# A change to a kernel

A Trainium2 kernel in Tile for eight cores. Each change is traced through the code before it is run; then its result is given, and at the end why.

## The inputs

From the reference program:

~~~python
kernel_name = 'mk_adj_resnorm_d1_adj_r2_6d6bda'
_drawn_inputs = setup_float32
def setup_float32(seed: int=0):
    np.random.seed(seed)
    _w = jnp.asarray
    def _rec_inputs():
        import jax
        import jax.numpy as jnp
        _gk = jax.random.key(0)
        x = -0.003407 + 1.001 * jax.random.normal(jax.random.fold_in(_gk, 1), (1354, 128), jnp.float32)
        _w = (1.0 + jnp.arange(1354, dtype=jnp.float32)) ** (-0.5)
        _w = _w / _w.mean()
        _pij = jnp.clip(0.0014771 * _w[:, None] * _w[None, :], 0.0, 1.0)
        _a = jax.random.uniform(jax.random.fold_in(_gk, 2), (1354, 1354)) < _pij
        _a = jnp.logical_or(_a, jnp.swapaxes(_a, -1, -2))
        _a = jnp.logical_or(_a, jnp.eye(1354, dtype=bool))
        _af = _a.astype(jnp.float32)
        _af = _af * jax.random.uniform(jax.random.fold_in(_gk, 3), (1354, 1354), jnp.float32, 0.05, 1)
        adj = _af
        return (x, adj)
    x, adj = _rec_inputs()
    def _L0_gnn_setup():
        import jax, jax.numpy as jnp
        import numpy as np
        LN_EPS = 1e-05
        key = jax.random.key(0)
        ks = jax.random.split(key, 6)
        N, D = (512, 128)
        return {'node_feats': jax.random.normal(ks[0], (N, D), dtype=jnp.float32), 'adj': jax.random.uniform(ks[1], (N, N), dtype=jnp.float32), 'msg_w': jax.random.normal(ks[2], (D, 2 * D), dtype=jnp.float32) * 0.05, 'msg_b': jax.random.normal(ks[3], (D,), dtype=jnp.float32) * 0.05, 'upd_w': jax.random.normal(ks[4], (D, 2 * D), dtype=jnp.float32) * 0.05, 'upd_b': jax.random.normal(ks[5], (D,), dtype=jnp.float32) * 0.05, 'ln_w': jnp.ones((D,), dtype=jnp.float32), 'ln_b': jnp.zeros((D,), dtype=jnp.float32)}
    _L0_gnn_all = _L0_gnn_setup()
    _L0_gnn_in = {k: v for k, v in _L0_gnn_all.items() if k in ('msg_w', 'msg_b', 'upd_w', 'upd_b', 'ln_w', 'ln_b')}
    del _L0_gnn_all
    return {'x': x, 'adj': adj, 'L0_gnn_msg_w': _L0_gnn_in['msg_w'], 'L0_gnn_msg_b': _L0_gnn_in['msg_b'], 'L0_gnn_upd_w': _L0_gnn_in['upd_w'], 'L0_gnn_upd_b': _L0_gnn_in['upd_b'], 'L0_gnn_ln_w': _L0_gnn_in['ln_w'], 'L0_gnn_ln_b': _L0_gnn_in['ln_b']}
def setup_float32(seed=0):
    import zlib
    import numpy as np
    out = dict(_drawn_inputs(seed))
    spreads = {'L0_gnn_ln_w': (1.0, 0.2), 'L0_gnn_ln_b': (0.0, 0.1)}
    factors = {'L0_gnn_msg_b': 3.884, 'L0_gnn_upd_b': 2.909}
    for name, (base, spread) in spreads.items():
        noise = np.random.default_rng([zlib.crc32(name.encode()), seed]).standard_normal(out[name].shape)
        drawn = base * np.exp(spread * noise) if base else spread * noise
        out[name] = jnp.asarray(drawn.astype(out[name].dtype))
    for name, factor in factors.items():
        out[name] = (out[name] * factor).astype(out[name].dtype)
    return out
def setup_inputs():
    return {k: jnp.asarray(v).astype(jnp.bfloat16) for k, v in setup_float32(0).items()}
~~~

## The kernel

This version passes the check below.

~~~python
import concourse.bass as bass
import concourse.tile as tile
from concourse import mybir
dt = mybir.dt
AF = mybir.ActivationFunctionType
ALU = mybir.AluOpType
BF, F32 = dt.bfloat16, dt.float32
N, D = 1354, 128
NP = 89
NR = 2 * NP
SP = (128, NR - 128)
PX = NR // 2 - (NR - 128)
BW = 125
NB = 11
UN = 25
ROT = 75
WRAP = NB * BW
TW = WRAP + ROT
SOFF = TW
CH = [(0, 450), (450, 950), (950, 1354)]
BLK = [(0, 3), (3, 7), (7, 11)]
SEG = (7, 3, 4)
NC = 8 * sum(SEG)
NBR = 2
NBM = 4
NBT = NBR + NBM
NA = 2045
NBL = 2 * NBT * 128
def input_shard_spec():
    return {}
def kernel(tc, ins, outs):
    nc = tc.nc
    x, adj = ins["x"], ins["adj"]
    msg_w, msg_b = ins["L0_gnn_msg_w"], ins["L0_gnn_msg_b"]
    upd_w, upd_b = ins["L0_gnn_upd_w"], ins["L0_gnn_upd_b"]
    ln_w, ln_b = ins["L0_gnn_ln_w"], ins["L0_gnn_ln_b"]
    out = outs[0]
    with tc.manual_schedule(), tc.sbuf_pool(name="sb", bufs=1) as sb, tc.psum_pool(name="pt", bufs=3) as pt, tc.psum_pool(name="pm", bufs=1) as pm, tc.psum_pool(name="pd", bufs=3) as pdp:
        def st(name, shape, d):
            return sb.tile(shape, d, name=name)
        adjr = st("adjr", [NP, 2, TW], BF)
        key = st("key", [128, 2 * NB, NP], F32)
        xs = st("xs", [128, 2, D], BF)
        xf = st("xf", [128, 2, D], F32)
        xb = st("xb", [128, 2, D], F32)
        aggd = st("aggd", [128, NR], BF)
        xall = st("xall", [123, 11, D], BF)
        xl = st("xl", [1, D], BF)
        wm = st("wm", [128, 2 * D], BF)
        wu = st("wu", [128, 2 * D], BF)
        mb = st("mb", [128, 1], BF)
        ub = st("ub", [1, D], BF)
        lnw = st("lnw", [128, D], BF)
        lnb = st("lnb", [128, D], BF)
        nc.scalar.preload_act_table(AF.Gelu)
        xp = x[0:1353, :].rearrange("(p b) f -> p b f", b=11)
        nc.scalar.dma_start(out=xall[0:123, 0:6, :], in_=xp[:, 0:6])
        nc.scalar.dma_start(out=xall[0:123, 6:11, :], in_=xp[:, 6:11])
        pid = nc.sync.partition_id()
        def rows(t, p0, p1):
            return x[0:1344, :].rearrange("(p t c) n -> c t p n", t=2, c=8)[bass.ds(pid, 1), t, p0:p1, :].rearrange("o p n -> (o p) n")
        def tail(src):
            return src[1344:1354, :].rearrange("(t j) n -> j t n", t=2)
        nc.scalar.dma_start(out=adjr[84:89, :, 0:N], in_=tail(adj))
        am = adj[0:1344, :].rearrange("(p t c) n -> c p t n", t=2, c=8)
        for c0, c1 in CH:
            nc.sync.dma_start(out=adjr[0:84, :, c0:c1], in_=am[bass.ds(pid, 1), :, :, c0:c1].rearrange("o p t n -> (o p) t n"))
        for sl, src in ((0, rows(1, 0, 84)), (NP, rows(0, 0, PX)), (128, rows(0, PX, 84)), (84, x[1349:1354, :]), (NP + 84, x[1344:1349, :])):
            nc.sync.dma_start(out=xs[sl % 128:sl % 128 + src.shape[0], sl // 128, :], in_=src)
        nc.sync.dma_start(out=wu[:], in_=upd_w[:, :])
        nc.sync.dma_start(out=ub[:], in_=upd_b.rearrange("(o f) -> o f", o=1))
        nc.sync.dma_start(out=lnb[:], in_=ln_b.rearrange("(o f) -> o f", o=1).broadcast_to([128, D]))
        nc.sync.dma_start(out=lnw[:], in_=ln_w.rearrange("(o f) -> o f", o=1).broadcast_to([128, D]))
        ident = st("ident", [128, 128], BF)
        ii = st("ii", [128, 128], dt.int32)
        nc.gpsimd.iota(ii[:], [[-1, 128]], base=0, channel_multiplier=1)
        key16 = key[:].bitcast(dt.uint16).rearrange("p b (r two) -> p b r two", two=2)
        keybf = key[:].bitcast(BF).rearrange("p b (r two) -> p b r two", two=2)
        def codes(ci):
            b0, b1 = BLK[ci]
            nb = b1 - b0
            for t in range(2):
                at = 2 * b0 + t * nb
                nc.gpsimd.iota(key16[:, at:at + nb, :, 0], [[256 * BW // UN, nb], [1, NP]], base=256 * ((BW * b0 + ROT * t) // UN) + NP * (1 - t), channel_multiplier=0, allow_small_or_imprecise_dtypes=True)
        pi = st("pi", [128, 2], dt.int32)
        nc.gpsimd.iota(pi[:], [[0, 2]], base=0, channel_multiplier=1)
        pcA = st("pcA", [128, 8, 8], F32)
        nc.gpsimd.iota(pcA[:], [[16, 8], [0, 8]], base=0, channel_multiplier=0, allow_small_or_imprecise_dtypes=True)
        pcB = st("pcB", [128, 4, 2, NBM], F32)
        nc.gpsimd.iota(pcB[:], [[0, 4], [16, 2], [0, NBM]], base=0, channel_multiplier=0, allow_small_or_imprecise_dtypes=True)
        codes(0)
        nc.gpsimd.dma_start(out=wm[:], in_=msg_w[:, :])
        nc.gpsimd.dma_start(out=xl[:], in_=x[1353:1354, :])
        nc.gpsimd.dma_start(out=mb[:], in_=msg_b.rearrange("(p o) -> p o", o=1))
        codes(1)
        codes(2)
        nc.gpsimd.tensor_copy(adjr[:, 1, WRAP:TW], adjr[:, 1, 0:ROT])
        iro = st("iro", [128, NR], BF)
        nc.gpsimd.iota(iro[:], [[1, NR]], base=0, channel_multiplier=0, allow_small_or_imprecise_dtypes=True)
        low = st("low", [NP, N], BF)
        adj16 = adjr[:].bitcast(dt.uint16)
        nc.gpsimd.tensor_tensor(low[:].bitcast(dt.uint16), adj16[:, 0, 0:N], adj16[:, 1, 0:N], ALU.max)
        wz = st("wz", [128, 512], BF)
        nc.vector.memset(wz[:], 0.0)
        nc.vector.memset(adjr[:, :, N:WRAP], 0.0)
        nc.vector.memset(aggd[:], 0.0)
        quad = st("quad", [128, 1], F32)
        for q in range(4):
            nc.vector.memset(quad[32 * q:32 * q + 32, :], 16384.0 * q)
        ones_r = st("ones_r", [1, 128], BF)
        nc.vector.memset(ones_r[:], 1.0)
        eps = st("eps", [128, 1], F32)
        nc.vector.memset(eps[:], 1e-5)
        topA = st("topA", [128, 8], F32)
        nc.vector.memset(topA[:], 0.0)
        rest = st("rest", [BW, NC], F32)
        rest2 = st("rest2", [BW, NC], F32)
        left = st("left", [128, 4], F32)
        nc.vector.memset(left[:], 0.0)
        ones_c = st("ones_c", [128, 1], BF)
        nc.vector.memset(ones_c[:], 1.0)
        r16 = st("r16", [128, 16], F32)
        nc.vector.memset(r16[96:128, :], 0.0)
        tab = st("tab", [128, TW + NR], BF)
        dT, sT = tab[:, 0:TW], tab[:, SOFF:SOFF + NR]
        nc.vector.memset(tab[:, N:WRAP], 0.0)
        gA = st("gA", [128, 2048], BF)
        nc.vector.memset(gA[:, NA:], 0.0)
        idxA = st("idxA", [128, 128], dt.uint16)
        idxB = st("idxB", [128, 2 * NBT * 8], dt.uint16)
        nc.vector.tensor_scalar(ident[:], ii[:], 0.0, None, ALU.is_equal)
        sel = st("sel", [128, 8, 8, 16], BF)
        nc.vector.tensor_copy(sel[:], ident[:].rearrange("p (g b) -> p g b", b=16).unsqueeze(2).broadcast_to([128, 8, 8, 16]))
        p16 = st("p16", [128, 1], F32)
        nc.vector.tensor_scalar(pi[:, 1:2], pi[:, 0:1], 15, None, ALU.bitwise_and)
        nc.vector.tensor_copy(p16[:], pi[:, 1:2])
        nc.vector.tensor_scalar(pcA[:], pcA[:], p16[:, 0:1], None, ALU.add)
        nc.vector.tensor_scalar(pcB[:], pcB[:], p16[:, 0:1], None, ALU.add)
        cand = st("cand", [BW, NC // 8, 8], F32)
        wT = st("wT", [128, 4, 128], BF)
        wsT, wdT, uxT, uaT = (wT[:, k, :] for k in range(4))
        xT = st("xT", [128, 128, 11], BF)
        xTf = xT[:].rearrange("d p b -> d (p b)")
        xrT = st("xrT", [128, NR], BF)
        def turned():
            return pt.tile([128, 512], F32, name="ps")[:].bitcast(BF).rearrange("p (b f) -> p b f", f=128)
        def spin(n, w=512):
            junk = pdp.tile([128, 512], F32, name="pd")
            for _ in range(n):
                nc.tensor.matmul(junk[:, 0:w], lhsT=wz[:, 0:128], rhs=wz[:, 0:w], start=True, stop=True)
        spin(5)
        def turn_x(b0, b1, copy):
            pxb = pdp.tile([128, 512], F32, name="pd")
            pxa = pxb[:].bitcast(BF).rearrange("p (b f) -> p b f", f=128)
            for b in range(b0, b1):
                nc.tensor.transpose(pxa[:, b - b0, 0:123], xall[:, b, :], ident[0:123, 0:123])
            copy(xT[:, 0:123, b0:b1].rearrange("d p b -> d b p"), pxa[:, 0:b1 - b0, 0:123])
        turn_x(0, 6, nc.scalar.copy)
        turn_x(6, 11, nc.vector.tensor_copy)
        for ci, (b0, b1) in enumerate(BLK):
            nb = b1 - b0
            for t in range(2):
                at = 2 * b0 + t * nb
                ps = turned()
                for k in range(nb):
                    lo = (b0 + k) * BW + ROT * t
                    nc.tensor.transpose(ps[0:BW, k, 0:NP], adjr[:, t, lo:lo + BW], ident[0:NP, 0:NP])
                nc.scalar.copy(keybf[0:BW, at:at + nb, :, 1], ps[0:BW, 0:nb, 0:NP])
            if ci == 1:
                pwm = turned()
                for k in range(2):
                    nc.tensor.transpose(pwm[:, k, :], wm[:, k * 128:k * 128 + 128], ident[:])
                nc.tensor.transpose(pwm[:, 2, 0:1], xl[:], ident[0:1, 0:1])
                nc.scalar.copy(wT[:, 0:2, :], pwm[:, 0:2, :])
                nc.scalar.copy(xT[:, 123, 0:1], pwm[:, 2, 0:1])
            ks = key[0:BW, 2 * b0:2 * b1, :].rearrange("p b r -> p (b r)")
            for q in range(SEG[ci]):
                nc.vector.max(cand[:, sum(SEG[0:ci]) + q, :], ks[:, q::SEG[ci]])
        for c0 in range(0, N, 512):
            n = min(512, N - c0)
            pd = pdp.tile([128, 512], F32, name="pd")
            nc.tensor.matmul(pd[:, 0:n], lhsT=wdT, rhs=xTf[:, c0:c0 + n], start=True, stop=True)
            nc.scalar.copy(dT[:, c0:c0 + n], pd[:, 0:n])
            if c0 == 0:
                nc.gpsimd.tensor_copy(dT[:, WRAP:TW], dT[:, 0:ROT])
        pw4 = turned()
        pwx = pw4[:].rearrange("p b f -> p (b f)")
        for t, n in enumerate(SP):
            nc.tensor.transpose(pwx[:, 128 * t:128 * t + n], xs[0:n, t, :], ident[0:n, 0:n])
        for k in range(2):
            nc.tensor.transpose(pw4[:, 2 + k, :], wu[:, k * 128:k * 128 + 128], ident[:])
        nc.scalar.copy(xrT[:], pwx[:, 0:NR])
        spin(4)
        psd = pdp.tile([128, 512], F32, name="pd")
        nc.tensor.matmul(psd[:, 0:NR], lhsT=wsT, rhs=xrT[:], start=True, stop=True)
        spin(1, 256)
        nc.scalar.activation(sT, psd[:, 0:NR], AF.Identity, bias=mb[:, 0:1])
        psi = pm.tile([128, 512], F32, name="psi")
        agg = psi[:, 256:256 + NR]
        psn = pm.tile([128, 2, D], F32, name="psn")
        def wrapped(fld, nf, nk, c0):
            ps = psi[:, c0:c0 + nf * 8 * nk].rearrange("p (f g k) -> p f g k", f=nf, g=8)
            for g in range(8):
                nc.tensor.matmul(ps[:, :, g, :], lhsT=sel[:, g].rearrange('p a b -> p (a b)'), rhs=fld, start=(g == 0), stop=(g == 7), skip_group_check=True)
            return ps
        def update(t, lhsT, rhs, start=False, stop=False):
            nc.tensor.matmul(psn[0:SP[t], t, :], lhsT=lhsT, rhs=rhs, start=start, stop=stop, skip_group_check=True)
        def base():
            for t, n in enumerate(SP):
                update(t, xrT[:, 128 * t:128 * t + n], uxT, start=t == 0)
                update(t, ones_r[:, 0:n], ub[:])
        def onehot(keys, fld, k, tag):
            W = st(f"W{tag}{k}", [128, NR], BF)
            nc.vector.tensor_scalar(W[:], iro[:], fld[:, 0, k:k + 1], keys.bitcast(BF)[:, 2 * k + 1:2 * k + 2], ALU.is_equal, ALU.mult)
            return W
        def onehot_act(k):
            away = st(f"away{k}", [128, NR], BF)
            W = st(f"WA{k}", [128, NR], BF)
            nc.scalar.activation(away[:], iro[:], AF.Abs, bias=nslot[:, k:k + 1])
            nc.scalar.activation(W[:], away[:], AF.Relu, scale=nval[:, k:k + 1], bias=val[:, k:k + 1])
            return W
        candf = cand[:].rearrange("p a b -> p (a b)")
        nc.vector.max(topA[0:BW, :], candf)
        fldA = st("fldA", [128, 2, 8], BF)
        byA = topA[:].bitcast(dt.uint8).rearrange("p (k f) -> p f k", f=4)
        nc.vector.tensor_copy(fldA[:], byA[:, 0:2, :])
        val, nval, nslot = (st(k, [128, 8], F32) for k in ("val", "nval", "nslot"))
        nc.gpsimd.tensor_copy(val[:], topA[:].bitcast(BF).rearrange("p (k two) -> p k two", two=2)[:, :, 1])
        nc.gpsimd.tensor_scalar(nval[:], val[:], -1.0, None, ALU.mult)
        nc.gpsimd.tensor_scalar(nslot[:], fldA[:, 0, :], -1.0, None, ALU.mult)
        psiA = wrapped(fldA[:], 2, 8, 0)
        nc.vector.match_replace(rest[:], topA[0:BW, :], candf, 0.0)
        nc.vector.max(r16[0:BW, 0:8], rest[:])
        nc.vector.scalar_tensor_tensor(idxA[:, 0:64].rearrange("p (k g) -> p g k", g=8), psiA[:, 1], float(UN), pcA[:], ALU.mult, ALU.add)
        nc.vector.tensor_scalar(idxA[:, 64:128].rearrange("p (k g) -> p g k", g=8), psiA[:, 0], float(SOFF), None, ALU.add)
        nc.scalar.copy(wT[:, 2:4, :], pw4[:, 2:4, :])
        nc.gpsimd.indirect_copy(gA[:, 0:NA], tab[:], idxA[:], i_know_this_is_slow=True)
        spin(3)
        fldR = st("fldR", [128, 2, NBR], BF)
        byR = r16[:].bitcast(dt.uint8).rearrange("p (k f) -> p f k", f=4)
        nc.vector.match_replace(rest2[:], r16[0:BW, 0:8], rest[:], 0.0)
        nc.vector.tensor_copy(fldR[:], byR[:, 0:2, 0:NBR])
        psiR = wrapped(fldR[:], 2, NBR, 128)
        spin(1)
        base()
        spin(3)
        nc.vector.max(r16[0:BW, 8:16], rest2[:])
        rh = r16[:].bitcast(dt.uint16).rearrange("p (k two) -> p k two", two=2)
        nc.vector.tensor_scalar(rh[:, NBR:, 0], rh[:, NBR:, 0], quad[:, 0:1], None, ALU.add)
        mg = st("mg", [32, 4, 16 - NBR], F32)
        for q in range(4):
            (nc.vector.tensor_copy, nc.scalar.copy)[q // 2](mg[:, q, :], r16[32 * q:32 * q + 32, NBR:])
        idxd = idxB[:, 0:NBT * 8].rearrange("p (k g) -> p g k", g=8)
        idxs = idxB[:, NBT * 8:2 * NBT * 8].rearrange("p (k g) -> p g k", g=8)
        neg = st("neg", [NP, N], BF)
        nc.scalar.activation(neg[:], low[:], AF.Relu, scale=-1.0, accum_out=left[0:NP, 0:1])
        mg2 = st("mg2", [32, 4, 16 - NBR], F32)
        topT = st("topT", [32, 16], F32)
        nc.vector.max(topT[:, 0:8], mg[:])
        nc.vector.scalar_tensor_tensor(idxd[:, :, 0:NBR], psiR[:, 1], float(UN), pcA[:, :, 0:NBR], ALU.mult, ALU.add)
        nc.vector.match_replace(mg2[:], topT[:, 0:8], mg[:], 0.0)
        nc.vector.tensor_scalar(idxs[:, :, 0:NBR], psiR[:, 0], float(SOFF), None, ALU.add)
        nc.vector.max(topT[:, 8:16], mg2[:])
        nc.vector.tensor_copy(left[0:BW, 2:3], r16[0:BW, 15:16])
        fldT = st("fldT", [32, 3, 4 * NBM], BF)
        byT = topT[:].bitcast(dt.uint8).rearrange("p (k f) -> p f k", f=4)
        st63 = st("st63", [32, 4 * NBM], dt.uint8)
        nc.vector.tensor_scalar(st63[:], byT[:, 1, 0:4 * NBM], 63, None, ALU.bitwise_and)
        nc.vector.tensor_copy(fldT[:, 0:2, :], byT[:, 0:2, 0:4 * NBM])
        nc.vector.tensor_copy(fldT[:, 2, :], st63[:])
        topB = st("topB", [128, NBM], F32)
        for q in range(4):
            nc.scalar.copy(topB[32 * q:32 * q + 32, :], topT[:, NBM * q:NBM * q + NBM])
        nc.vector.reduce_max(left[0:BW, 1:2], cand[:, :, 7], axis=mybir.AxisListType.X)
        nc.vector.tensor_copy(left[0:32, 3:4], topT[:, 4 * NBM - 1:4 * NBM])
        wsA = [None] * 8
        wsA[0] = onehot(topA[:], fldA, 0, "A")
        wsA[1] = onehot_act(1)
        lb = st("lb", [128, 4], BF)
        nc.vector.tensor_scalar(lb[:], left[:], -1.0, None, ALU.is_ge)
        psiB = psi[:, 160:160 + 24 * NBM].rearrange("p (f g k) -> p f g k", f=3, g=8)
        for g in range(8):
            k0 = g // 2 * NBM
            nc.tensor.matmul(psiB[:, :, g, :], lhsT=sel[0:32, g % 2].rearrange('p a b -> p (a b)'), rhs=fldT[:, :, k0:k0 + NBM], start=(g == 0), stop=(g == 7), skip_group_check=True)
        psf = psi[0:1, 500:504]
        nc.tensor.matmul(psf, lhsT=ones_c[:], rhs=lb[:], start=True, stop=True, skip_group_check=True)
        missed = st("missed", [1, 1], dt.int32)
        ib = st("ib", [128, 8, NBM], F32)
        pcb = pcB[:].rearrange("p a b k -> p (a b) k")
        nc.vector.scalar_tensor_tensor(ib[:], psiB[:, 2], UN - 0.5, pcb, ALU.mult, ALU.add)
        nc.vector.tensor_scalar(idxs[:, :, NBR:], psiB[:, 0], float(SOFF), None, ALU.add)
        nc.vector.scalar_tensor_tensor(idxd[:, :, NBR:], psiB[:, 1], 0.5, ib[:], ALU.mult, ALU.add)
        gB = st("gB", [128, NBL], BF)
        nc.vector.reduce_max(missed[:], psf, axis=mybir.AxisListType.X)
        nc.gpsimd.indirect_copy(gB[:], tab[:], idxB[:], i_know_this_is_slow=True)
        for t, n in enumerate(SP):
            nc.gpsimd.tensor_copy(xf[0:n, t, :], xs[0:n, t, :])
            nc.gpsimd.tensor_tensor(xb[0:n, t, :], xf[0:n, t, :], lnb[0:n, :], ALU.add)
        def messages(gg, nk, h, n, tag):
            G = st(f"G{tag}{h}", [128, n * 128], BF)
            pre = pdp.tile([128, 512], F32, name="pd")
            for k in range(n):
                for half in range(2):
                    c0 = (half * nk + h + k) * 128
                    nc.tensor.matmul(pre[:, k * 128:k * 128 + 128], lhsT=gg[:, c0:c0 + 128], rhs=ident[:], start=half == 0, stop=half == 1)
            nc.scalar.activation(G[:], pre[:, 0:n * 128], AF.Gelu)
            return [G[:, k * 128:k * 128 + 128] for k in range(n)]
        def scatter(Gs, ws, last=False):
            for k, (G, W) in enumerate(zip(Gs, ws)):
                nc.tensor.matmul(agg, lhsT=G, rhs=W[:], start=False, stop=last and k == len(Gs) - 1, skip_group_check=True)
        spin(1)
        GA = messages(gA, 8, 0, 4, "A") + messages(gA, 8, 4, 4, "A")
        for k in (3, 4, 5):
            wsA[k] = onehot(topA[:], fldA, k, "A")
        flag = nc.values_load(missed[0:1, 0:1], min_val=0, max_val=128)
        with tc.If(flag > 0):
            for kept in (topA, r16, topB, val, nval, *(W for W in wsA if W)):
                nc.vector.memset(kept[:], 0.0)
            sf = st("sf", [128, NR], F32)
            nc.vector.tensor_copy(sf[:], sT)
            aggT = st("aggT", [128, NR], F32)
            def pairs(r, t):
                one = st(f"one{t}", [NP, 128], BF)
                nc.vector.tensor_copy(one[:], ident[0:NP, bass.ds(r, 1)].broadcast_to([NP, 128]))
                g = st(f"g{t}", [128, N], F32)
                nc.scalar.activation(g[:], dT[:, 0:N], AF.Gelu, bias=sf[:, bass.ds(r + NP * (1 - t), 1)])
                part = st("part", [128, 3], F32)
                for k in range(3):
                    c0, c1 = 512 * k, min(512 * k + 512, N)
                    arow = pt.tile([128, 512], F32, name="ps")
                    nc.tensor.matmul(arow[:, 0:c1 - c0], lhsT=one[:], rhs=adjr[:, t, c0:c1], start=True, stop=True)
                    nc.vector.scalar_tensor_tensor(g[:, c0:c1], g[:, c0:c1], 1.0, arow[:, 0:c1 - c0], ALU.mult, ALU.mult, accum_out=part[:, k:k + 1])
                nc.vector.reduce_sum(aggT[:, bass.ds(r + NP * (1 - t), 1)], part[:], axis=mybir.AxisListType.X)
            with tc.For_i(0, 85, 5) as p0:
                for i in range(10):
                    pairs(p0 + i // 2, i % 2)
            for i in range(85, NP):
                for t in range(2):
                    pairs(i, t)
            nc.vector.tensor_copy(aggd[:], aggT[:])
        nc.tensor.matmul(agg, lhsT=ident[:], rhs=aggd[:], start=True, stop=False, skip_group_check=True)
        for k in (6, 7):
            wsA[k] = onehot(topA[:], fldA, k, "A")
        wsA[2] = onehot_act(2)
        fldB = st("fldB", [128, 1, NBM], BF)
        nc.vector.tensor_copy(fldB[:, 0, :], topB[:].bitcast(dt.uint8).rearrange("p (k f) -> p f k", f=4)[:, 0, :])
        for i, k in enumerate((0, 1, 3, 4, 5, 6, 7)):
            spin(1, 256 if i < 5 else 128)
            scatter(GA[k:k + 1], wsA[k:k + 1])
        wsB = [onehot(r16[:], fldR, k, "R") for k in range(NBR)] + [onehot(topB[:], fldB, k, "M") for k in range(NBM)]
        GB = [messages(gB, NBT, h, 2, "B") for h in range(0, NBT, 2)]
        scatter(GA[2:3], wsA[2:3])
        for i, Gs in enumerate(GB):
            scatter(Gs, wsB[2 * i:2 * i + 2], last=i == len(GB) - 1)
        aggb = st("aggb", [128, NR], BF)
        nc.scalar.copy(aggb[:], agg)
        for t, n in enumerate(SP):
            update(t, aggb[:, 128 * t:128 * t + n], uaT, stop=True)
        def tiles(name, w, d):
            return [st(f"{name}{t}", [n, w], d) for t, n in enumerate(SP)]
        h0, hh, uu, zz = (tiles(k, D, F32) for k in ("h0", "hh", "uu", "zz"))
        mine = tiles("mine", D, BF)
        every = [st(f"every{t}", [SP[t], 8, D], BF) for t in range(2)]
        s6 = [tiles(f"s6{k}", 6, F32) for k in range(2)]
        mv = [tiles(f"mv{k}", 2, F32) for k in range(2)]
        sd = [tiles(f"sd{k}", 1, F32) for k in range(2)]
        e2, rs = tiles("e2", 1, F32), tiles("rs", 1, F32)
        for t, n in enumerate(SP):
            nc.scalar.activation(h0[t][:], psn[0:n, t, :], AF.Gelu)
        nc.scalar.preload_act_table(AF.Sqrt)
        for t, n in enumerate(SP):
            nc.vector.tensor_tensor(hh[t][:], h0[t][:], xf[0:n, t, :], ALU.add)
        def stats(k, src, bias):
            for t in range(2):
                nc.vector.bn_stats(s6[k][t][:], src[t][:])
            for t in range(2):
                nc.vector.bn_aggr(mv[k][t][:], s6[k][t][:])
                nc.scalar.activation(sd[k][t][:], mv[k][t][:, 1:2], AF.Sqrt, bias=bias[t])
        stats(0, hh, [eps[0:n, 0:1] for n in SP])
        for t, n in enumerate(SP):
            nc.vector.scalar_tensor_tensor(uu[t][:], hh[t][:], mv[0][t][:, 0:1], lnw[0:n, :], ALU.subtract, ALU.mult)
        for t in range(2):
            nc.vector.tensor_scalar(e2[t][:], mv[0][t][:, 1:2], 1e-5, 1e-5, ALU.add, ALU.mult)
        for t, n in enumerate(SP):
            nc.vector.scalar_tensor_tensor(zz[t][:], xb[0:n, t, :], sd[0][t][:, 0:1], uu[t][:], ALU.mult, ALU.add)
        stats(1, zz, [e2[t][:, 0:1] for t in range(2)])
        for t in range(2):
            nc.vector.reciprocal(rs[t][:], sd[1][t][:])
        for t in range(2):
            nc.vector.tensor_scalar(mine[t][:], zz[t][:], mv[1][t][:, 0:1], rs[t][:, 0:1], ALU.subtract, ALU.mult)
        with tc.collective(replica_groups=[list(range(8))], shared_outs=[every[0][:], every[1][:]], sems=2) as cc:
            for t in range(2):
                cc.remote_dma_broadcast_einops(every[t][:], mine[t][:], remote_sem=cc.sems[t], repeat="R p f -> S p R f")
            for t in range(2):
                cc.wait_inc(cc.sems[t], 16, acquire=[every[t][:]])
        oa = out[:, :]
        def store(eng, t, s0, n, row):
            eng.dma_start(out=bass.AP(oa.tensor, oa.offset + row * D, [[16 * D, n], [1, 8 * D]]), in_=every[t][s0:s0 + n].rearrange("p c f -> p (c f)"))
        nc.scalar.dma_start(out=out[1349:1354, :], in_=mine[0][84:89, :])
        nc.scalar.dma_start(out=out[1344:1349, :], in_=mine[1][84 - PX:89 - PX, :])
        store(nc.sync, 0, 0, 84, 8)
        store(nc.scalar, 0, NP, PX, 0)
        store(nc.sync, 1, 0, 84 - PX, 16 * PX)
~~~

## The check

Each version is built for the chip and then run in the instruction-level simulator with its race detector on. The run must end, and the outputs must be finite and agree with the reference within bounds. A version can fail by a data race, a semaphore race, a deadlock, NaN or inf, wrong values, a read of memory that it has not written, or a refusal by the build. The simulator fills memory that was never written with NaN and refuses most reads of bytes that still belong to an earlier tile. Tile gives a tile its slot at its first write; tiles of one tag take their slots in the order in which the code first writes them, while other ready work may be reordered; a deadlock over slots is found when the kernel is built.

## Change 1, to the kernel above

~~~diff
--- before.py
+++ after.py
@@ -1,6 +1,7 @@
 import concourse.bass as bass
 import concourse.tile as tile
 from concourse import mybir
+from concourse.libnrt import PhysicalAddress, get_dma_mask_from_physical, logical_to_physical_core_id
 dt = mybir.dt
 AF = mybir.ActivationFunctionType
 ALU = mybir.AluOpType
@@ -81,13 +82,13 @@
             nb = b1 - b0
             for t in range(2):
                 at = 2 * b0 + t * nb
-                nc.gpsimd.iota(key16[:, at:at + nb, :, 0], [[256 * BW // UN, nb], [1, NP]], base=256 * ((BW * b0 + ROT * t) // UN) + NP * (1 - t), channel_multiplier=0, allow_small_or_imprecise_dtypes=True)
+                nc.gpsimd.iota(key16[:, at:at + nb, :, 0], [[BW // UN, nb], [256, NP]], base=(BW * b0 + ROT * t) // UN + 256 * NP * (1 - t), channel_multiplier=0, allow_small_or_imprecise_dtypes=True)
         pi = st("pi", [128, 2], dt.int32)
         nc.gpsimd.iota(pi[:], [[0, 2]], base=0, channel_multiplier=1)
         pcA = st("pcA", [128, 8, 8], F32)
         nc.gpsimd.iota(pcA[:], [[16, 8], [0, 8]], base=0, channel_multiplier=0, allow_small_or_imprecise_dtypes=True)
         pcB = st("pcB", [128, 4, 2, NBM], F32)
-        nc.gpsimd.iota(pcB[:], [[0, 4], [16, 2], [0, NBM]], base=0, channel_multiplier=0, allow_small_or_imprecise_dtypes=True)
+        nc.gpsimd.iota(pcB[:], [[0, 4], [16, 2], [0, NBM]], base=-64 * (2 * UN - 1), channel_multiplier=0, allow_small_or_imprecise_dtypes=True)
         codes(0)
         nc.gpsimd.dma_start(out=wm[:], in_=msg_w[:, :])
         nc.gpsimd.dma_start(out=xl[:], in_=x[1353:1354, :])
@@ -106,7 +107,7 @@
         nc.vector.memset(aggd[:], 0.0)
         quad = st("quad", [128, 1], F32)
         for q in range(4):
-            nc.vector.memset(quad[32 * q:32 * q + 32, :], 16384.0 * q)
+            nc.vector.memset(quad[32 * q:32 * q + 32, :], 64.0 * q)
         ones_r = st("ones_r", [1, 128], BF)
         nc.vector.memset(ones_r[:], 1.0)
         eps = st("eps", [128, 1], F32)
@@ -136,6 +137,9 @@
         nc.vector.tensor_copy(p16[:], pi[:, 1:2])
         nc.vector.tensor_scalar(pcA[:], pcA[:], p16[:, 0:1], None, ALU.add)
         nc.vector.tensor_scalar(pcB[:], pcB[:], p16[:, 0:1], None, ALU.add)
+        every = [st(f"every{t}", [n, 8, D], BF) for t, n in enumerate(SP)]
+        for t in range(2):
+            nc.vector.memset(every[t][:], 0.0)
         cand = st("cand", [BW, NC // 8, 8], F32)
         wT = st("wT", [128, 4, 128], BF)
         wsT, wdT, uxT, uaT = (wT[:, k, :] for k in range(4))
@@ -209,9 +213,9 @@
             for t, n in enumerate(SP):
                 update(t, xrT[:, 128 * t:128 * t + n], uxT, start=t == 0)
                 update(t, ones_r[:, 0:n], ub[:])
-        def onehot(keys, fld, k, tag):
+        def onehot(keys, slot, k, tag):
             W = st(f"W{tag}{k}", [128, NR], BF)
-            nc.vector.tensor_scalar(W[:], iro[:], fld[:, 0, k:k + 1], keys.bitcast(BF)[:, 2 * k + 1:2 * k + 2], ALU.is_equal, ALU.mult)
+            nc.vector.tensor_scalar(W[:], iro[:], slot[:, k:k + 1], keys.bitcast(BF)[:, 2 * k + 1:2 * k + 2], ALU.is_equal, ALU.mult)
             return W
         def onehot_act(k):
             away = st(f"away{k}", [128, NR], BF)
@@ -227,12 +231,12 @@
         val, nval, nslot = (st(k, [128, 8], F32) for k in ("val", "nval", "nslot"))
         nc.gpsimd.tensor_copy(val[:], topA[:].bitcast(BF).rearrange("p (k two) -> p k two", two=2)[:, :, 1])
         nc.gpsimd.tensor_scalar(nval[:], val[:], -1.0, None, ALU.mult)
-        nc.gpsimd.tensor_scalar(nslot[:], fldA[:, 0, :], -1.0, None, ALU.mult)
+        nc.gpsimd.tensor_scalar(nslot[:], fldA[:, 1, :], -1.0, None, ALU.mult)
         psiA = wrapped(fldA[:], 2, 8, 0)
         nc.vector.match_replace(rest[:], topA[0:BW, :], candf, 0.0)
         nc.vector.max(r16[0:BW, 0:8], rest[:])
-        nc.vector.scalar_tensor_tensor(idxA[:, 0:64].rearrange("p (k g) -> p g k", g=8), psiA[:, 1], float(UN), pcA[:], ALU.mult, ALU.add)
-        nc.vector.tensor_scalar(idxA[:, 64:128].rearrange("p (k g) -> p g k", g=8), psiA[:, 0], float(SOFF), None, ALU.add)
+        nc.vector.scalar_tensor_tensor(idxA[:, 0:64].rearrange("p (k g) -> p g k", g=8), psiA[:, 0], float(UN), pcA[:], ALU.mult, ALU.add)
+        nc.vector.tensor_scalar(idxA[:, 64:128].rearrange("p (k g) -> p g k", g=8), psiA[:, 1], float(SOFF), None, ALU.add)
         nc.scalar.copy(wT[:, 2:4, :], pw4[:, 2:4, :])
         nc.gpsimd.indirect_copy(gA[:, 0:NA], tab[:], idxA[:], i_know_this_is_slow=True)
         spin(3)
@@ -257,39 +261,38 @@
         mg2 = st("mg2", [32, 4, 16 - NBR], F32)
         topT = st("topT", [32, 16], F32)
         nc.vector.max(topT[:, 0:8], mg[:])
-        nc.vector.scalar_tensor_tensor(idxd[:, :, 0:NBR], psiR[:, 1], float(UN), pcA[:, :, 0:NBR], ALU.mult, ALU.add)
+        nc.vector.scalar_tensor_tensor(idxd[:, :, 0:NBR], psiR[:, 0], float(UN), pcA[:, :, 0:NBR], ALU.mult, ALU.add)
         nc.vector.match_replace(mg2[:], topT[:, 0:8], mg[:], 0.0)
-        nc.vector.tensor_scalar(idxs[:, :, 0:NBR], psiR[:, 0], float(SOFF), None, ALU.add)
+        nc.vector.tensor_scalar(idxs[:, :, 0:NBR], psiR[:, 1], float(SOFF), None, ALU.add)
         nc.vector.max(topT[:, 8:16], mg2[:])
         nc.vector.tensor_copy(left[0:BW, 2:3], r16[0:BW, 15:16])
         fldT = st("fldT", [32, 3, 4 * NBM], BF)
         byT = topT[:].bitcast(dt.uint8).rearrange("p (k f) -> p f k", f=4)
-        st63 = st("st63", [32, 4 * NBM], dt.uint8)
-        nc.vector.tensor_scalar(st63[:], byT[:, 1, 0:4 * NBM], 63, None, ALU.bitwise_and)
-        nc.vector.tensor_copy(fldT[:, 0:2, :], byT[:, 0:2, 0:4 * NBM])
-        nc.vector.tensor_copy(fldT[:, 2, :], st63[:])
+        tl = topT[:].bitcast(dt.uint16).rearrange("p (k two) -> p k two", two=2)
+        nc.vector.tensor_scalar(fldT[:, 2, :].bitcast(dt.uint16), tl[:, :, 0], 63, 0x4300, ALU.bitwise_and, ALU.bitwise_or)
+        nc.vector.tensor_copy(fldT[:, 0:2, :], byT[:, 0:2, :])
         topB = st("topB", [128, NBM], F32)
         for q in range(4):
             nc.scalar.copy(topB[32 * q:32 * q + 32, :], topT[:, NBM * q:NBM * q + NBM])
         nc.vector.reduce_max(left[0:BW, 1:2], cand[:, :, 7], axis=mybir.AxisListType.X)
         nc.vector.tensor_copy(left[0:32, 3:4], topT[:, 4 * NBM - 1:4 * NBM])
         wsA = [None] * 8
-        wsA[0] = onehot(topA[:], fldA, 0, "A")
+        wsA[0] = onehot(topA[:], fldA[:, 1], 0, "A")
         wsA[1] = onehot_act(1)
         lb = st("lb", [128, 4], BF)
-        nc.vector.tensor_scalar(lb[:], left[:], -1.0, None, ALU.is_ge)
+        nc.vector.tensor_scalar(lb[:], left[:], 2.0 ** -126, None, ALU.is_ge)
         psiB = psi[:, 160:160 + 24 * NBM].rearrange("p (f g k) -> p f g k", f=3, g=8)
         for g in range(8):
             k0 = g // 2 * NBM
             nc.tensor.matmul(psiB[:, :, g, :], lhsT=sel[0:32, g % 2].rearrange('p a b -> p (a b)'), rhs=fldT[:, :, k0:k0 + NBM], start=(g == 0), stop=(g == 7), skip_group_check=True)
-        psf = psi[0:1, 500:504]
+        psf = pt.tile([128, 512], F32, name="ps")[0:1, 0:4]
         nc.tensor.matmul(psf, lhsT=ones_c[:], rhs=lb[:], start=True, stop=True, skip_group_check=True)
         missed = st("missed", [1, 1], dt.int32)
         ib = st("ib", [128, 8, NBM], F32)
         pcb = pcB[:].rearrange("p a b k -> p (a b) k")
         nc.vector.scalar_tensor_tensor(ib[:], psiB[:, 2], UN - 0.5, pcb, ALU.mult, ALU.add)
-        nc.vector.tensor_scalar(idxs[:, :, NBR:], psiB[:, 0], float(SOFF), None, ALU.add)
-        nc.vector.scalar_tensor_tensor(idxd[:, :, NBR:], psiB[:, 1], 0.5, ib[:], ALU.mult, ALU.add)
+        nc.vector.tensor_scalar(idxs[:, :, NBR:], psiB[:, 1], float(SOFF), None, ALU.add)
+        nc.vector.scalar_tensor_tensor(idxd[:, :, NBR:], psiB[:, 0], 0.5, ib[:], ALU.mult, ALU.add)
         gB = st("gB", [128, NBL], BF)
         nc.vector.reduce_max(missed[:], psf, axis=mybir.AxisListType.X)
         nc.gpsimd.indirect_copy(gB[:], tab[:], idxB[:], i_know_this_is_slow=True)
@@ -311,7 +314,7 @@
         spin(1)
         GA = messages(gA, 8, 0, 4, "A") + messages(gA, 8, 4, 4, "A")
         for k in (3, 4, 5):
-            wsA[k] = onehot(topA[:], fldA, k, "A")
+            wsA[k] = onehot(topA[:], fldA[:, 1], k, "A")
         flag = nc.values_load(missed[0:1, 0:1], min_val=0, max_val=128)
         with tc.If(flag > 0):
             for kept in (topA, r16, topB, val, nval, *(W for W in wsA if W)):
@@ -340,14 +343,14 @@
             nc.vector.tensor_copy(aggd[:], aggT[:])
         nc.tensor.matmul(agg, lhsT=ident[:], rhs=aggd[:], start=True, stop=False, skip_group_check=True)
         for k in (6, 7):
-            wsA[k] = onehot(topA[:], fldA, k, "A")
+            wsA[k] = onehot(topA[:], fldA[:, 1], k, "A")
         wsA[2] = onehot_act(2)
-        fldB = st("fldB", [128, 1, NBM], BF)
-        nc.vector.tensor_copy(fldB[:, 0, :], topB[:].bitcast(dt.uint8).rearrange("p (k f) -> p f k", f=4)[:, 0, :])
+        fldB = st("fldB", [128, NBM], BF)
+        nc.vector.tensor_copy(fldB[:], topB[:].bitcast(dt.uint8).rearrange("p (k f) -> p f k", f=4)[:, 1, :])
         for i, k in enumerate((0, 1, 3, 4, 5, 6, 7)):
             spin(1, 256 if i < 5 else 128)
             scatter(GA[k:k + 1], wsA[k:k + 1])
-        wsB = [onehot(r16[:], fldR, k, "R") for k in range(NBR)] + [onehot(topB[:], fldB, k, "M") for k in range(NBM)]
+        wsB = [onehot(r16[:], fldR[:, 1], k, "R") for k in range(NBR)] + [onehot(topB[:], fldB[:], k, "M") for k in range(NBM)]
         GB = [messages(gB, NBT, h, 2, "B") for h in range(0, NBT, 2)]
         scatter(GA[2:3], wsA[2:3])
         for i, Gs in enumerate(GB):
@@ -360,7 +363,6 @@
             return [st(f"{name}{t}", [n, w], d) for t, n in enumerate(SP)]
         h0, hh, uu, zz = (tiles(k, D, F32) for k in ("h0", "hh", "uu", "zz"))
         mine = tiles("mine", D, BF)
-        every = [st(f"every{t}", [SP[t], 8, D], BF) for t in range(2)]
         s6 = [tiles(f"s6{k}", 6, F32) for k in range(2)]
         mv = [tiles(f"mv{k}", 2, F32) for k in range(2)]
         sd = [tiles(f"sd{k}", 1, F32) for k in range(2)]
@@ -389,10 +391,16 @@
         for t in range(2):
             nc.vector.tensor_scalar(mine[t][:], zz[t][:], mv[1][t][:, 0:1], rs[t][:, 0:1], ALU.subtract, ALU.mult)
         with tc.collective(replica_groups=[list(range(8))], shared_outs=[every[0][:], every[1][:]], sems=2) as cc:
-            for t in range(2):
-                cc.remote_dma_broadcast_einops(every[t][:], mine[t][:], remote_sem=cc.sems[t], repeat="R p f -> S p R f")
-            for t in range(2):
-                cc.wait_inc(cc.sems[t], 16, acquire=[every[t][:]])
+            for arm in tc.SwitchCoreId([mybir.EngineType.Pool]):
+                rank = arm.logical % 8
+                own = [logical_to_physical_core_id(arm.logical - rank + r, arm.node_id_4) for r in range(8)]
+                masks = [get_dma_mask_from_physical(p, own[0]) for p in own]
+                root = PhysicalAddress.from_phys(own[0], node_id=arm.node_id_4)
+                for t in range(2):
+                    cc.remote_dma(every[t][:, rank, :], mine[t][:], remote_sem=cc.sems[t], pid=root.pnc, routing_id=root.rid, dma_engine_mask=masks[rank])
+                if rank == 0:
+                    for t in range(2):
+                        cc.wait_inc(cc.sems[t], sum(bin(m).count("1") for m in masks), acquire=[every[t][:]])
         oa = out[:, :]
         def store(eng, t, s0, n, row):
             eng.dma_start(out=bass.AP(oa.tensor, oa.offset + row * D, [[16 * D, n], [1, 8 * D]]), in_=every[t][s0:s0 + n].rearrange("p c f -> p (c f)"))
~~~

### Trace

1. The hunks in order:
 - A new import of physical-core helpers.
 - `codes`: the uint16 code becomes block + 256·slot.
 - `pcB` gets base -64·49, and `quad` becomes 64·q.
 - `every` moves up to an early `st` and is zeroed by VectorE.
 - `onehot` takes a slot view, and `nslot`, `psiA` and `psiR` swap fields 0 and 1.
 - `fldT[:,2]` becomes a uint16 and/or operation, and `st63` goes.
 - `lb` compares with 2^-126 instead of -1.0.
 - `psf` moves from bank `psi` to a `pt` tile of tag "ps".
 - `psiB` fields swap, and `fldB` becomes [128, NBM] from byte 1.
 - The broadcast becomes a per-core `remote_dma` into core own[0], with a wait only at rank 0.

2. Does the new code fit 16 bits? The step is `[[BW // UN, nb], [256, NP]]`, so 5 per block and 256 per row.
 - First: b=0, t=1, r=0 gives base 75//25 = 3 and slot 0.
 - Middle: b=3, t=0, r=0 gives 15 + 256·89 = 22799.
 - Last: b=10, t=0, r=88 gives 50 + 256·177 = 45362, and t=1 reaches block 53 with slot 88.
 - All are below 65536, the low byte is at most 53, and the high byte is at most 177. Codes stay distinct inside a partition, so the max and `match_replace` steps still see unique keys for real entries.

3. Can `quad` carry into the slot byte? Block 53 + 64·3 = 245, below 256. The add on `rh[:, NBR:, 0]` stays below 2^24, so it is exact in the fp32 ALU. Rows 125 to 127 of `r16` hold zero and become 192, a harmless code with value bits zero.

4. Consumers of the bytes.
 - `byA[:, 0:2]` now holds block and slot. `idxA` uses `psiA[:, 0]` times 25 and `psiA[:, 1]` plus SOFF. `idxs` and `idxd` take `psiR` and `psiB` in the same swapped order.
 - One-hots: `fldA[:, 1]`, `fldR[:, 1]`, and `fldB` from byte 1 of `topB`. `nslot` reads `fldA[:, 1, :]`. No old slot reader of field 0 remains.
 - Both pointer scalars of `onehot` are bf16, which meets the shared-dtype rule in the Trainium skill's page on DVE scalar operands.

5. The B index. `fldT[:, 2, :].bitcast(dt.uint16)` is (code & 63) | 0x4300. As bf16, 0x4300 is 128 with a mantissa step of 1, so it reads 128 + block.
 - `ib` = 24.5·(128 + block) + pcb, and 24.5·128 = 3136 = 64·49, which the new `pcB` base subtracts.
 - Adding 0.5·(block + 64q) gives 25·block + 32q + 16b + p16, the wanted column.
 - Largest index: 25·53 + 124 = 1449, inside TW = 1450. Halves cancel exactly, so the uint16 output holds an integer.
 - Shapes: `tl[:, :, 0]` is [32,16] and `byT[:, 0:2, :]` is [32,2,16], equal to 4·NBM. Both ops are bitwise on a 2-byte SBUF operand, a form VectorE's raw-bit mode handles.

6. The `lb` threshold. With -1.0 every nonnegative `left` passes, so the old flag was always positive and the dense branch always ran. With 2^-126, empty entries (bf16 half zero, code only) are subnormal and give 0, while real weights of at least about 0.05 give 1.
 - So does the sparse path, formerly masked, now decide the values? It can.
 - If it overflows, column 7 of a segment, `r16[:, 15]` or topT's last entry is a normal number. The flag is then set, the kept tiles are zeroed and `aggd` supplies the sum.
 - If not, the one-hots carry all edges: topA 8, R 2, and 16 merged across quadrants. `left` was zeroed first, and `low` contributes zero for nonnegative weights. Steps 2 to 5 give the right indices, and both branches are sound.

7. `psf` in a new bank. Pools hold pt 3 + pm 2 + pd 3 = 8 banks, and the tag is the existing "ps".
 - Allocation order: six transposes with `pwm` fifth, then `pw4`, then `psf` ninth. It reuses the slot of the sixth tile, whose only reader is a key copy issued long before. `pw4` is another slot.
 - `start=True` clears only that bank. `psi` loses a bit clear it did not need, because `psiB` is started at g==0 and `agg` by the `aggd` matmul.
 - `reduce_max` reads columns 0:4, all written. No slot cycle arises, since `psf` is consumed before the If.

8. `every`. Both tiles are [n, 8, D] bf16 at 2 KiB per partition, merely moved, so there is no space growth. The memsets write all bytes before any read. Can a peer's remote write meet the memset on core 0? `every` stands in `shared_outs`, whose ready signal follows earlier accesses to the tile, and collectives have such signals that peers wait for.

9. The collective. Each arm sends `mine[t]` into `every[t][:, rank, :]` on own[0]. Partitions (128 or 50) and D match, and the eight rank slices are disjoint.
 - Is the wait count right? Rank 0 waits for the sum of popcounts over eight masks, and each sender uses `masks[rank]`. That fits one increment per participating engine. The old total of 16 for eight senders is two apiece, the same kind of count.
 - The two t use different semaphores, so fills cannot mix. Only Pool issues the sends and the wait. The wait acquires `every[t]`, and the later stores depend on it.
 - The internals of `remote_dma` and `SwitchCoreId` are not printed.

10. Other ranks. They never receive, yet `store` runs everywhere, so ranks 1 to 7 store zeros from `every` to rows 0:1344. These are finite written bytes, so there is no uninitialised read.
 - Would this be a wrong value? Only if the outputs of ranks other than 0 are compared, or if `out` is one shared tensor. The printed lines do not say.
 - In the old version every core stored the whole result, which fits either reading. The memset serves cores whose `every` never receives data, and core 0's output is complete under the new scheme.

11. Weighing. The arithmetic recoding is consistent in every consumer, the fallback threshold is sound, and PSUM slots close. The riskiest new access is the remote write into core 0's `every`, closed by `shared_outs` and the popcount `wait_inc`. The residual danger is wrong values from the zeroed outputs of ranks 1 to 7, with a build or semaphore complaint over the per-rank arms next. The forecast is that the version passes.

Verdict before the run: it passes the check (chance of passing: 70 in 100).

### Result

The version passed the check.

## Why change 1 passed

A near version read memory that it had not written, or went out of bounds:

~~~text
concourse.bass_interp.WorkerFailure: Worker process crashed during simulation: 2 (exit code 1), 4 (exit code 1), 5 (exit code 1), 6 (exit code 1), 8 (exit code 1)
Worker 2 raised RuntimeError: Attempt to read data for sbuf tensor every0_840 (id: 152) accessed memory that's uninitialized
(The other workers' errors are in this exception's `raised`, and on stderr.)
~~~

From that version to this one (the hunks that bear on the fault; 11 others are left out):

~~~diff
--- before.py
+++ after.py
@@ -138,4 +138,7 @@
         nc.vector.tensor_scalar(pcA[:], pcA[:], p16[:, 0:1], None, ALU.add)
         nc.vector.tensor_scalar(pcB[:], pcB[:], p16[:, 0:1], None, ALU.add)
+        every = [st(f"every{t}", [n, 8, D], BF) for t, n in enumerate(SP)]
+        for t in range(2):
+            nc.vector.memset(every[t][:], 0.0)
         cand = st("cand", [BW, NC // 8, 8], F32)
         wT = st("wT", [128, 4, 128], BF)
@@ -362,5 +364,4 @@
         h0, hh, uu, zz = (tiles(k, D, F32) for k in ("h0", "hh", "uu", "zz"))
         mine = tiles("mine", D, BF)
-        every = [st(f"every{t}", [SP[t], 8, D], BF) for t in range(2)]
         s6 = [tiles(f"s6{k}", 6, F32) for k in range(2)]
         mv = [tiles(f"mv{k}", 2, F32) for k in range(2)]
~~~

The easiest place to break was the gather onto one core. Every arm runs `cc.remote_dma(every[t][:, rank, :], mine[t][:], ...)` towards `own[0]`, so no printed line delivers data to `every` on ranks 1 to 7. Yet the `store` calls after the collective run on all eight cores and read `every`.

The line that keeps this right is `nc.vector.memset(every[t][:], 0.0)`. It writes both tiles completely on each core, 8·128·2 = 2048 bytes per partition, before any store. Without it the near version stopped with "sbuf tensor every0_840 ... accessed memory that's uninitialized". `every0` is the t=0 tile, and five workers are listed as crashed; how worker numbers map to ranks is not printed. The deciding rule, that unwritten memory may as a rule not be read, comes from the check and the message.

Only the rank 0 arm announces a count. By default `cc.wait_inc` executes nothing; it makes that core's later reads and writes of `every` wait, and the join pads the other arms to that total, so their stores are not stranded.

On core 0 the memset must precede the peers' writes. Likely the collective's handling of `shared_outs` orders them; the detector found no race, though the ordering code is not printed.

On a chip. No chip run of this version is shown, and a pass in the simulator leaves that open.

The trace in hindsight. Steps 8 and 10 decided it: the memset covers `every`, and ranks 1 to 7 store it unreceived.

Step 9 is false in "Only Pool issues the sends and the wait": here, without `block_collective=True`, `cc.wait_inc` on `cc.sems[t]` executes nothing; core 0's later accesses to `every` carry the wait. It also missed that the join pads the count for ranks 1 to 7.

The result settles two doubts for this check: zeros stored over rows 0:1344 by the other ranks are accepted, and the popcount total is met. Step 9's one increment per engine was a guess, since `remote_dma` is not printed; step 8's ready-signal ordering also rested on unseen code.

The recounts hold: 45362, 245, 3136, 1449 against TW = 1450, and `psf` as the ninth "ps" tile.

To carry over. When a broadcast to all cores becomes a gather onto one, check which later reads of the receive buffer still run on the other cores, and which line writes those bytes there first.
